# A change to a kernel

A Trainium2 kernel in raw Bass. Each change is traced through the code before it is run; then its result is given, and at the end why.

## The inputs

From the reference program:

~~~python
kernel_name = 'mk_vit_tower_d2_tok_img256_r4_19ad4b'
~~~

The reference program's inputs, by name, type and shape:

~~~text
x: float32 [2, 64, 64, 64]
L0_tok_conv1_w: float32 [16, 64]
L0_tok_conv1_b: float32 [16]
L0_tok_bn_gamma: float32 [16]
L0_tok_bn_beta: float32 [16]
L0_tok_bn_mean: float32 [16]
L0_tok_bn_var: float32 [16]
L0_tok_conv2_w: float32 [9, 16]
L0_tok_conv2_b: float32 [9]
L0_attn_Wq: float32 [64, 64]
L0_attn_bq: float32 [64]
L0_attn_Wk: float32 [64, 64]
L0_attn_bk: float32 [64]
L0_attn_Wv: float32 [64, 64]
L0_attn_bv: float32 [64]
L0_attn_beta: float32 [2]
L0_ffn_Wr: float32 [64, 8]
L0_ffn_W1s: float32 [64, 256]
L0_ffn_b1s: float32 [256]
L0_ffn_W2s: float32 [256, 64]
L0_ffn_b2s: float32 [64]
L0_ffn_W1p: float32 [8, 64, 256]
L0_ffn_b1p: float32 [8, 256]
L0_ffn_W2p: float32 [8, 256, 64]
L0_ffn_b2p: float32 [8, 64]
L1_attn_Wqkv: float32 [64, 192]
L1_attn_bqkv: float32 [192]
L1_ffn_ln1_w: float32 [64]
L1_ffn_ln2_w: float32 [64]
L1_ffn_wq: float32 [64, 64]
L1_ffn_wk: float32 [32, 64]
L1_ffn_wv: float32 [32, 64]
L1_ffn_wo: float32 [64, 64]
L1_ffn_router_w: float32 [8, 64]
L1_ffn_w1: float32 [8, 170, 64]
L1_ffn_w2: float32 [8, 64, 170]
L1_ffn_w3: float32 [8, 170, 64]
~~~

## The kernel

This version passes the check below. Parts that the changes do not touch are left out, as marked.

~~~python
from contextlib import ExitStack
import numpy as np
import concourse.bass as bass
from concourse import mybir
ALU = mybir.AluOpType
ACT = mybir.ActivationFunctionType
F32 = mybir.dt.float32
BF16 = mybir.dt.bfloat16
AX = mybir.AxisListType
P = 128
B = 2
C = 64
S = 64
N = C * S
NT = N // P
T = B * NT
QB = 512
NQ = N // QB
# ... lines 19 to 24 left out
NH, NKV, HD = 4, 2, 16
# ... lines 26 to 33 left out
    def sem(name):
        taken.append(nc.alloc_semaphore(prefix + name))
        return taken[-1]
    return sem
def involution_stage(nc, t, H):
# ... lines 39 to 41 left out
    with ExitStack() as ctx:
        sb = lambda n, s, d=F32: ctx.enter_context(nc.sbuf_tensor(n, s, d))
        ps = lambda n, s, d=F32: ctx.enter_context(nc.psum_tensor(n, s, d))
        sem = stage_semaphores(nc, ctx, "")
        rows = [sb(f"x_rows{i}", [P, B, NT, S + 2]) for i in range(3)]
# ... lines 47 to 58 left out
        zeroed = [sem(f"zeroed{i}") for i in range(3)]
# ... lines 60 to 67 left out
        with nc.Block() as block:
            @block.sync
            def _(sp):
# ... lines 71 to 74 left out
                sp.dma_start(xc[:, 0:N], t["x_chan"][:, 0:N]).then_inc(xc_in[0], 16)
                for im in range(B):
                    for i in (1, 0, 2):
                        if im == 0:
                            sp.wait_ge(zeroed[i], 1)
                        for half_p in range(2):
                            lo, hi = max(0, 1 - i), min(S, S + 1 - i)
                            src = t["x_rows"][half_p * S + lo + i - 1:half_p * S + hi + i - 1, im]
                            sp.dma_start(rows[i][half_p * S + lo:half_p * S + hi, im, :, 1:S + 1],
                                         src).then_inc(rows_in[im], 16)
                    if im == 0:
                        sp.dma_start(xc[:, N:2 * N], t["x_chan"][:, N:2 * N]).then_inc(xc_in[1], 16)
                for im in range(B):
                    sp.wait_ge(wd_ready, (im + 1) * half)
                    sp.dma_start(t["wd_dram"][:, im * N:(im + 1) * N], wd[:, im, :]).then_inc(wd_out, 16)
# ... lines 90 to 130 left out
            def taps(eng, step, prod, t0, t1):
                n = 0
                for im in range(B):
# ... lines 134 to 136 left out
                    for i in range(TAPS):
# ... lines 138 to 142 left out
                        eng.tensor_tensor(acc if i == 0 else prod[:, i % 2, :, :], x, w,
                                          ALU.mult).then_inc(step, 1)
                        n += 1
                        if i:
                            eng.wait_ge(step, n)
                            eng.tensor_tensor(acc, acc, prod[:, i % 2, :, :], ALU.add).then_inc(step, 1)
                            n += 1
            @block.gpsimd
            def _(pool):
                pool.memset(rows[2][:, :, :, :], 0.0).then_inc(zeroed[2], 1)
                taps(pool, g_step, prod_g, DVE_T, NT)
            @block.vector
            def _(dve):
                dve.memset(rows[1][:, :, :, 0:S + 2:S + 1], 0.0).then_inc(zeroed[1], 1)
                dve.memset(rows[0][:, :, :, :], 0.0).then_inc(zeroed[0], 1)
                dve.wait_ge(small_in, 64)
                dve.tensor_scalar(bn[:, 5:6], bn[:, 4:5], 1e-5, None, ALU.add).then_inc(bn_ready, 1)
# ... lines 160 to 163 left out
                dve.tensor_tensor(bn[:, 7:8], bn[:, 0:1], bn[:, 3:4], ALU.subtract).then_inc(bn_ready, 1)
                dve.wait_ge(bn_ready, 4)
                dve.scalar_tensor_tensor(out=bn[:, 7:8], in0=bn[:, 7:8], scalar=bn[:, 6:7], in1=bn[:, 2:3],
                                         op0=ALU.mult, op1=ALU.add).then_inc(bn_ready, 1)
                taps(dve, v_step, prod_v, 0, DVE_T)
def norm_stage(nc, name, H, XT, ident, centred, eps, gain=None, U=None, parts=None):
    turns = U is None
    G = 16
    NG = T // G
    with ExitStack() as ctx:
        sb = lambda n, s, d=F32: ctx.enter_context(nc.sbuf_tensor(name + n, s, d))
        sem = stage_semaphores(nc, ctx, name)
# ... lines 176 to 178 left out
        tr_ps = [ctx.enter_context(nc.psum_tensor(f"{name}tr_ps{i}", [C, G // 4, QB], F32)) for i in range(2)]
# ... lines 180 to 183 left out
        rest = sb("rest", [C, G * P]) if parts else None
        tokens = lambda g: slice(g * G * P, (g + 1) * G * P)
        with nc.Block() as block:
            @block.vector
            def _(dve):
                n = 0
                for g in range(NG + 2 if parts else NG + 1):
                    k = g % 2
                    if g < NG:
                        x = H[:, g * G:(g + 1) * G, :]
                        if centred:
                            dve.tensor_reduce(st[:, 0, k, :], x, AX.X, ALU.add).then_inc(v_step, 1)
                            dve.wait_ge(v_step, n + 1)
                            dve.tensor_scalar(st[:, 0, k, :], st[:, 0, k, :], -1.0 / C, None,
                                              ALU.mult).then_inc(v_step, 1)
# ... lines 199 to 202 left out
                            dve.tensor_tensor(xc[:, k, :, :], x,
                                              st[:, 0, k, :].unsqueeze(2).broadcast_to([P, G, C]),
                                              ALU.add).then_inc(xc_ready, 1)
                    if 0 < g <= NG:
                        k = (g - 1) % 2
                        dve.wait_ge(sq_ready, g)
                        dve.tensor_reduce(st[:, 1, k, :], sq[:, k, :, :], AX.X, ALU.add).then_inc(v_step, 1)
                        dve.wait_ge(v_step, n + 1)
                        dve.tensor_scalar(st[:, 1, k, :], st[:, 1, k, :], 1.0 / C, eps, ALU.mult,
                                          ALU.add).then_inc(var_ready, 1)
# ... lines 213 to 220 left out
                        src = xc[:, k, :, :] if centred else H[:, (g - 1) * G:g * G, :]
                        dst = xc[:, k, :, :] if U is None else U[:, (g - 1) * G:g * G, :]
                        dve.tensor_tensor(dst, src,
                                          st[:, 3, k, :].unsqueeze(2).broadcast_to([P, G, C]),
                                          ALU.mult).then_inc(xn_ready, 1)
                    if parts and g >= 2:
# ... lines 227 to 231 left out
                        dve.scalar_tensor_tensor(
                            out=rest[:, :], in0=tr_ps[m % 2][:, :, :].rearrange("c a q -> c (a q)"),
                            scalar=1.0 if gain is None else gain, in1=hl[0:C, tokens(m)],
                            op0=ALU.mult, op1=ALU.subtract).then_inc(rest_ready, 1)
                        dve.wait_ge(mid_ready, m + 1)
                        dve.tensor_tensor(hl[C:2 * C, tokens(m)], rest[:, :], mh[0:C, tokens(m)],
                                          ALU.subtract).then_inc(low_ready, 1)
            @block.scalar
            def _(act):
                def copy_out(g):
                    act.wait_ge(transposed, g + 1)
                    out = parts[1][0:C, tokens(g)] if parts else XT[:, tokens(g)]
                    src = tr_ps[g % 2][:, :, :].rearrange("c a q -> c (a q)")
                    if gain is None:
                        act.activation(out, src, ACT.Copy).then_inc(xt_ready, 1)
                    else:
                        act.activation(out, src, ACT.Copy, scale=gain).then_inc(xt_ready, 1)
                    if parts:
                        act.wait_ge(rest_ready, g + 1)
                        act.activation(parts[0][0:C, tokens(g)], rest[:, :], ACT.Copy).then_inc(mid_ready, 1)
                for g in range(NG + 1):
                    if g < NG:
# ... lines 254 to 257 left out
                        src = xc[:, g % 2, :, :] if centred else H[:, g * G:(g + 1) * G, :]
                        act.activation(sq[:, g % 2, :, :], src, ACT.Square).then_inc(sq_ready, 1)
# ... lines 260 to 279 left out
M_ROW = 96
class AttentionShape:
    def __init__(self, causal, heads):
        self.causal, self.heads = causal, heads
        self.rows = heads * SUB
# ... lines 285 to 314 left out
    def _schedule(self):
# ... lines 316 to 322 left out
        while f < NQ * SUB:
# ... lines 324 to 340 left out
            at, _, kind = min((max(at, t), order, kind) for at, order, kind in ready)
# ... lines 342 to 390 left out
def attention_core(nc, ctx, name, sh, H, ident, identb, QT, KT, max_operands, V, mask, fin_rhs, ones):
    sb = lambda n, s, d=F32: ctx.enter_context(nc.sbuf_tensor(name + n, s, d))
    ps = lambda n, s, d=F32: ctx.enter_context(nc.psum_tensor(name + n, s, d))
    sem = stage_semaphores(nc, ctx, name + "core_")
    dt = QT.dtype
    heads, rows, halves, mr = sh.heads, sh.rows, sh.halves, sh.m_rows
# ... lines 397 to 401 left out
    max_ps = [ps(f"max_ps{i}", [P, QB]) for i in range(2)]
# ... lines 403 to 405 left out
    mx = sb("mx", [P, rows, NQ])
    nm = sb("nm", [P, 3, rows])
    nm_p = sb("nm_parts", [P, rows, mr], dt)
# ... lines 409 to 418 left out
    total_all = NQ * unit_steps
    v_image = NQ * ((5 if mr > 1 else 0) + SUB)
    f_all, n_all = NQ * SUB, NQ * halves
    turned = fin_ps[0:mr, :] if dt == F32 else fin_ps[0:mr, :].bitcast(BF16)
    def tensor(pe, im):
        turned_before = read_before = 0
        for step, j, i in sh.steps:
            q = sh.order[j]
            if step == "m":
# ... lines 428 to 432 left out
                for a, (qs, ks, k_rows) in enumerate(max_operands):
                    mm = pe.matmul(max_ps[n % 2][:, 0:keys], qs[0:k_rows, h, q0:q0 + P],
                                   ks[0:k_rows, sh.kv(h), c * QB:c * QB + keys], start=(a == 0),
                                   stop=a == len(max_operands) - 1 and not diagonal)
                if diagonal:
                    mm = pe.matmul(max_ps[n % 2][:, keys - P:keys], identb[:, :], mask[:, 0, :],
                                   start=False, stop=True)
                mm.then_inc(max_mm, 1)
            elif step == "u":
# ... lines 442 to 447 left out
                for a, (h, k) in enumerate(pair):
                    mm = pe.matmul(exp_ps[n % 2][:, a, c0:QB], KT[0:k_exp, sh.kv(h), k * P:(k + 1) * P],
                                   QT[0:k_exp, h, q * QB + c0:(q + 1) * QB], start=True, stop=not diagonal)
# ... lines 451 to 454 left out
            elif step == "p":
                pe.wait_ge(exp_done, im * sh.unit_all + sh.unit_first[j] + (i + 1) * PU)
                if i == 0 and j > 0:
                    pe.wait_ge(o_copied, im * NQ + j)
                for u in range(i * PU, (i + 1) * PU):
                    pair, c0, _ = sh.units[j][u]
                    n = sh.unit_first[j] + u
                    for a, (h, k) in enumerate(pair):
                        row = sh.sum_rows * (h if sh.causal else a)
                        mm = pe.matmul(o_ps[row:row + sh.sum_rows, c0:QB], V[:, k, sh.kv(h), :],
# ... lines 465 to 467 left out
            elif step == "n":
                pe.wait_ge(nm_ready, im * NQ + j + 1)
# ... lines 470 to 477 left out
            elif step == "f":
                if i == 0:
                    pe.wait_ge(o_copied, im * NQ + j + 1)
# ... lines 481 to 511 left out
    def vector(dve, im):
# ... lines 513 to 518 left out
        for step, j, i in sh.steps:
            q = sh.order[j]
            if step == "m":
# ... lines 522 to 524 left out
                dve.tensor_reduce(mx[:, h * SUB + s, c:c + 1], max_ps[n % 2][:, 0:keys], AX.X,
                                  ALU.max).then_inc(max_read, 1)
            elif step == "c":
                dve.wait_ge(max_read, im * sh.max_all + sh.max_first[j + 1])
                tiles = mx[:, :, 0:sh.chunks(q)]
                if mr == 1:
                    dve.tensor_reduce(nm_p[:, :, 0], tiles, AX.X, ALU.max, negate=True).then_inc(nm_ready, 1)
                    dve.wait_ge(nm_ready, im * NQ + j + 1)
                else:
                    own_step(dve.tensor_reduce(nm[:, 0, :], tiles, AX.X, ALU.max, negate=True))
                    own_step(dve.tensor_copy(nm_p[:, :, 0], nm[:, 0, :]))
                    own_step(dve.tensor_tensor(nm[:, 1, :], nm[:, 0, :], nm_p[:, :, 0], ALU.subtract))
                    own_step(dve.tensor_copy(nm_p[:, :, 1], nm[:, 1, :]))
                    own_step(dve.tensor_tensor(nm[:, 2, :], nm[:, 1, :], nm_p[:, :, 1], ALU.subtract))
                    dve.tensor_copy(nm_p[:, :, 2], nm[:, 2, :]).then_inc(nm_ready, 1)
            elif step == "n":
                dve.wait_ge(nm_turned, im * n_all + j * halves + i + 1)
                hs = slice(i * heads // halves, (i + 1) * heads // halves)
                dve.tensor_copy(QT[M_ROW:M_ROW + mr, hs, q * QB:(q + 1) * QB],
                                turned[:, 0:per * P].rearrange("m (h t) -> m h t", t=QB)
                                ).then_inc(nm_rows, 1)
            elif step == "f":
# ... lines 547 to 550 left out
                if heads == 1:
                    h_tile = H[:, bass.ds(im * NT + (q * SUB + i), 1), :]
                    dve.scalar_tensor_tensor(out=h_tile, in0=fin[:, :, 0:C], scalar=rec[:, 0:1], in1=h_tile,
                                             op0=ALU.mult, op1=ALU.add).then_inc(fin_read, 1)
                else:
                    dve.wait_ge(head_step, (im * f_all + n + 1) * 3)
                    dve.tensor_tensor(scaled[:, n % 2, :, :], fin[:, :, 0:C],
                                      rec[:, :].unsqueeze(2).broadcast_to([P, heads, C]),
                                      ALU.mult).then_inc(fin_read, 1)
    def heads_onto_h(pool, im):
        for step, j, i in sh.steps:
# ... lines 562 to 568 left out
            pool.tensor_tensor(tile[:, 0:2, :], tile[:, 0:2, :], tile[:, 2:4, :], ALU.add).then_inc(head_step, 1)
            pool.wait_ge(head_step, count(1))
            pool.tensor_tensor(tile[:, 0, :], tile[:, 0, :], tile[:, 1, :], ALU.add).then_inc(head_step, 1)
            pool.wait_ge(head_step, count(2))
            pool.tensor_tensor(h_tile, h_tile, tile[:, 0:1, :], ALU.add).then_inc(head_step, 1)
            pool.wait_ge(head_step, count(3))
    def sum_of_units(pool, im):
        for step, j, i in sh.steps:
# ... lines 577 to 581 left out
            if i == 1:
                if j >= 2:
                    pool.wait_ge(fin_mm, im * f_all + (j - 1) * SUB)
                pool.tensor_tensor(block_sum, probs[:, (n - 1) % NP, :, :], probs[:, n % NP, :, :],
                                   ALU.add).then_inc(total_step, 1)
            else:
                pool.wait_ge(total_step, im * total_all + j * unit_steps + i - 1)
                pool.tensor_tensor(block_sum, block_sum, probs[:, n % NP, :, :], ALU.add).then_inc(total_step, 1)
    return tensor, scalar, vector, sum_of_units if heads == 1 else heads_onto_h, head_step, exp_ps, max_ps
def attention0_stage(nc, t, H, XT, ident, identb):
    sh = AttentionShape(causal=False, heads=1)
    with ExitStack() as ctx:
        sb = lambda n, s, d=F32: ctx.enter_context(nc.sbuf_tensor("at0_" + n, s, d))
        sem = stage_semaphores(nc, ctx, "at0_")
        QT, KT = sb("QT", [P, 1, N]), sb("KT", [P, 1, N])
# ... lines 597 to 603 stand in the diff
        w = sb("wqkv", [C, 3 * C])
        bias = sb("bias", [P, 2])
        beta = sb("beta", [P, 1])
        bv = sb("bias_v", [P, C])
        tensor, scalar, vector, sum_of_units, _, exp_ps, max_ps = attention_core(
            nc, ctx, "at0_", sh, H, ident, identb, QT, KT,
            [(QM[0], KM[0], P), (QM[1], KM[1], C + 16)], V, None, fin_rhs[:, :], ones[:, :])
# ... lines 611 to 617 stand in the diff
        with nc.Block() as block:
            @block.sync
            def _(sp):
                for im in range(B):
                    if im:
                        sp.wait_ge(v_mm, im * VG)
                    sp.dma_start(xb[:, :], XT[:, im * N:(im + 1) * N]).then_inc(x_in, 16)
                    if im == 0:
                        sp.dma_start(w[:, :], t["at0_w"]).then_inc(w_in, 16)
# ... lines 627 to 662 stand in the diff
                        if c >= 2:
                            pe.wait_ge(k_high, im * NQ + c - 1)
                            pe.wait_ge(q_ready, im * NQ + c - 1)
# ... lines 666 to 679 stand in the diff
                    pe.wait_ge(q_copy, im * NQ + NQ)
# ... lines 681 to 690 stand in the diff
                        cols = slice(c * QB, (c + 1) * QB)
                        keys = exp_ps[c % 2][C:2 * C, 0, :]
                        act.activation(KT[0:C, 0, cols], keys, ACT.Identity, bias=bias[C:2 * C, 1:2]).then_inc(k_ready, 1)
                        act.activation(KM[0][C:2 * C, 0, cols], keys, ACT.Identity,
                                       bias=bias[C:2 * C, 1:2]).then_inc(k_high, 1)
                        act.activation(QM[0][0:C, 0, cols], QT[0:C, 0, cols], ACT.Copy).then_inc(q_high, 1)
                        act.activation(QM[1][0:C, 0, cols], QT[0:C, 0, cols], ACT.Copy).then_inc(q_copy, 1)
                    scalar(act, im)
            def split(dve, im, c):
                cols = slice(c * QB, (c + 1) * QB)
                dve.wait_ge(k_ready, im * NQ + c + 1)
                dve.tensor_copy(KM[0][0:C, 0, cols], KT[0:C, 0, cols]).then_inc(k_split, 1)
                dve.wait_ge(q_high, im * NQ + c + 1)
                dve.tensor_tensor(QM[0][C:2 * C, 0, cols], QT[0:C, 0, cols], QM[0][0:C, 0, cols],
                                  ALU.subtract).then_inc(q_split, 1)
# ... lines 706 to 723 stand in the diff
                        dve.wait_ge(qk_mm, im * NQ + c + 1)
                        dve.tensor_scalar(QT[0:C, 0, cols], exp_ps[c % 2][0:C, 0, :],
# ... lines 726 to 738 stand in the diff
    HQK = NH + NKV
    GT = 8
    NG = NT // GT
    with ExitStack() as ctx:
        sb = lambda n, s, d=F32: ctx.enter_context(nc.sbuf_tensor("at1_" + n, s, d))
        sem = stage_semaphores(nc, ctx, "at1_")
        QT, KT = sb("QT", [P, NH, N], BF16), sb("KT", [P, NKV, N], BF16)
        V = sb("V", [P, NT, NKV, 32])
        xb = sb("x_image", [C, 2, GT * P])
        w = sb("wqkv", [C, P])
        wo = sb("wo", [P, NH * (C + 1)])
        mask = sb("mask", [P, 2, P], BF16)
        cos, sin = sb("cos", [P, NT, HD // 2]), sb("sin", [P, NT, HD // 2])
        qk = sb("qk", [P, GT, HQK, HD])
        rot = sb("rot", [P, GT, HQK, HD])
# ... lines 754 to 756 left out
        tensor, scalar, vector, heads_onto_h, head_step, exp_ps, max_ps = attention_core(
            nc, ctx, "at1_", sh, U, ident, identb, QT, KT, [(QT, KT, M_ROW)], V, mask, wo[:, :], None)
        w_in, x_in, filled = sem("w_in"), [sem("x_in0"), sem("x_in1")], sem("filled")
        qkv_mm, qk_ready, v_ready, rope = sem("qkv_mm"), sem("qk_ready"), sem("v_ready"), sem("rope")
# ... lines 761 to 764 left out
        TURN = [(QA, QT, slice(0, 2), lambda: exp_ps[0][:, 0, :]), (QA, QT, slice(2, 4), lambda: exp_ps[0][:, 1, :]),
                (KA, KT, slice(0, 2), lambda: exp_ps[1][:, 0, :])]
# ... lines 767 to 770 left out
        def spread(copy, slots, dst, src_heads, done):
            for p, slots_of_part in enumerate(slots):
                for s in slots_of_part:
                    ins = copy(dst[:, :, :, s, :], part[:, p, :, src_heads, :])
            ins.then_inc(done, 1)
        with nc.Block() as block:
            @block.sync
            def _(sp):
                for n in range(B * NG):
                    if n >= 2:
                        sp.wait_ge(qkv_mm, (n - 1) * CG)
                    sp.dma_start(xb[:, n % 2, :], XT[:, n * GT * P:(n + 1) * GT * P]).then_inc(x_in[n % 2], 16)
                    if n == 0:
                        for dst, src in loads:
                            sp.dma_start(dst, src).then_inc(w_in, 16)
            @block.gpsimd
            def _(pool):
                pool.memset(V[:, :, :, HD:32], 0.0).then_inc(filled, 1)
                pool.wait_ge(filled, 1)
                pool.memset(V[:, :, :, HD:HD + 1], 1.0).then_inc(filled, 1)
                pool.wait_ge(filled, 2)
                pool.memset(KT[M_ROW:M_ROW + sh.m_rows, :, :], 1.0).then_inc(filled, 1)
                pool.wait_ge(filled, 3)
                with pool.Fori(0, B) as im:
                    heads_onto_h(pool, im)
# ... lines 796 to 802 stand in the diff
                        for c in range(g * CG, (g + 1) * CG):
                            if c >= 2:
                                pe.wait_ge(qk_ready, im * NG * CG + (c - 1))
                                pe.wait_ge(v_ready, im * NG * CG + (c - 1))
                            for i in range(SUB):
                                k = (c % CG) * SUB + i
                                mm = pe.matmul(max_ps[c % 2][:, i * P:(i + 1) * P],
                                               xb[:, g % 2, k * P:(k + 1) * P], w[:, :], start=True, stop=True)
                            mm.then_inc(qkv_mm, 1)
                    project(0)
                    for g in range(NG):
                        if g + 1 < NG:
                            project(g + 1)
                        pe.wait_ge(qa_ready, im * NG + g + 1)
                        pe.wait_ge(ka_ready, im * NG + g + 1)
                        for c in range(g * CG, (g + 1) * CG):
                            for part_no, (src, _, heads, bank) in enumerate(TURN):
                                n = c * len(TURN) + part_no
                                if n >= len(TURN):
                                    pe.wait_ge(turned_out, im * TURNS + n - len(TURN) + 1)
                                for h in range(2):
                                    for i in range(SUB):
                                        mm = pe.transpose(
                                            bank().bitcast(BF16)[0:M_ROW, (h * SUB + i) * P:(h * SUB + i + 1) * P],
                                            src[:, (c % CG) * SUB + i, heads.start + h, :, :]
                                            .rearrange("p s d -> p (s d)"), identb[:, :])
# ... lines 829 to 834 stand in the diff
                with act.Fori(0, B) as im:
                    def projected_out(g):
                        for c in range(g * CG, (g + 1) * CG):
                            act.wait_ge(qkv_mm, im * NG * CG + (c + 1))
                            src = max_ps[c % 2][:, :].rearrange("p (i h d) -> p i h d", i=SUB, d=HD)
                            tiles = slice((c % CG) * SUB, (c % CG + 1) * SUB)
                            act.activation(qk[:, tiles, 0:NH, :], src[:, :, 0:NH, :], ACT.Copy, scale=HD ** -0.5)
                            act.activation(qk[:, tiles, NH:HQK, :], src[:, :, NH:HQK, :],
                                           ACT.Copy).then_inc(qk_ready, 1)
                            act.activation(V[:, c * SUB:(c + 1) * SUB, :, 0:HD],
                                           src[:, :, HQK:HQK + NKV, :], ACT.Copy).then_inc(v_ready, 1)
                    projected_out(0)
                    for g in range(NG):
                        act.wait_ge(parts_ready, im * NG + g + 1)
                        if g + 1 < NG:
# ... lines 850 to 853 left out
                        for c in range(g * CG, (g + 1) * CG):
                            for part_no, (_, dst, heads, bank) in enumerate(TURN):
                                act.wait_ge(turned, im * TURNS + c * len(TURN) + part_no + 1)
                                act.activation(dst[0:M_ROW, heads, c * QB:(c + 1) * QB],
                                               bank().bitcast(BF16)[0:M_ROW, :]
# ... lines 859 to 861 left out
            def _(dve):
                dve.wait_ge(w_in, 16 * len(loads))
                half = HD // 2
                dve.sem_inc(head_step, 6)
                with dve.Fori(0, B) as im:
                    for g in range(NG):
                        dve.wait_ge(qk_ready, im * NG * CG + (g + 1) * CG)
                        tiles = slice(g * GT, (g + 1) * GT)
                        table = lambda x: x[:, tiles, :].unsqueeze(2).broadcast_to([P, GT, HQK, half])
# ... lines 871 to 878 left out
                        step(dve.tensor_tensor(rlo, lo, table(cos), ALU.mult))
                        step(dve.tensor_tensor(tmp[:, :, :, :], hi, table(sin), ALU.mult))
                        step(dve.tensor_tensor(rlo, rlo, tmp[:, :, :, :], ALU.subtract))
                        step(dve.tensor_tensor(rhi, hi, table(cos), ALU.mult))
                        step(dve.tensor_tensor(tmp[:, :, :, :], lo, table(sin), ALU.mult))
                        step(dve.tensor_tensor(rhi, rhi, tmp[:, :, :, :], ALU.add))
# ... lines 885 to 889 left out
                        step(dve.tensor_tensor(r, r, part[:, 0, :, :, :], ALU.subtract))
                        step(dve.tensor_copy(part[:, 1, :, :, :], r))
                        step(dve.tensor_tensor(r, r, part[:, 1, :, :, :], ALU.subtract))
# ... lines 893 to 898 left out
def split_weights_stage(nc, name, sets):
    with ExitStack() as ctx:
        sem = stage_semaphores(nc, ctx, name)
        most = max(src.shape[1] for src, _ in sets)
        whole = ctx.enter_context(nc.sbuf_tensor(name + "w_whole", [2 * C, len(sets), most], F32))
        rest = ctx.enter_context(nc.sbuf_tensor(name + "w_rest", [2 * C, len(sets), most], F32))
        loaded = [sem(f"w_loaded{n}") for n in range(len(sets))]
        high, left, middle, low = sem("w_high"), sem("w_left"), sem("w_middle"), sem("w_low")
        upper, lower = slice(0, C), slice(C, 2 * C)
        with nc.Block() as block:
            @block.sync
            def _(sp):
                for n, (src, _) in enumerate(sets):
                    for rows in (upper, lower):
                        sp.dma_start(whole[rows, n, 0:src.shape[1]], src).then_inc(loaded[n], 16)
            @block.scalar
            def _(act):
                for n, (src, (hh, mm, lh)) in enumerate(sets):
                    k = src.shape[1]
                    act.wait_ge(loaded[n], 32)
                    act.activation(hh[:, 0:k], whole[:, n, 0:k], ACT.Copy).then_inc(high, 1)
                for n, (src, (hh, mm, lh)) in enumerate(sets):
                    k = src.shape[1]
                    act.wait_ge(left, n + 1)
                    act.activation(mm[:, 0:k], rest[:, n, 0:k], ACT.Copy).then_inc(middle, 1)
                act.wait_ge(middle, len(sets))
            @block.vector
            def _(dve):
                for n, (src, (hh, mm, lh)) in enumerate(sets):
                    k = src.shape[1]
                    dve.wait_ge(high, n + 1)
                    dve.tensor_tensor(rest[:, n, 0:k], whole[:, n, 0:k], hh[:, 0:k],
                                      ALU.subtract).then_inc(left, 1)
                    dve.tensor_copy(lh[lower, 0:k], hh[lower, 0:k]).then_inc(low, 1)
                for n, (src, (hh, mm, lh)) in enumerate(sets):
                    k = src.shape[1]
                    dve.wait_ge(middle, n + 1)
                    dve.tensor_tensor(lh[upper, 0:k], rest[upper, n, 0:k], mm[upper, 0:k],
                                      ALU.subtract).then_inc(low, 1)
                dve.wait_ge(low, 2 * len(sets))
def hidden_plan(experts, size):
    plan, blocks = [], 0
    for k in range(-(-experts * size // P)):
        touched = range(k * P // size, min(experts, -(-(k + 1) * P // size)))
        plan.append([(e, blocks + i, e * size >= k * P, (e + 1) * size <= (k + 1) * P)
                     for i, e in enumerate(touched)])
        blocks += len(touched)
    return plan, blocks
def moe_stage(nc, name, t, H, parts, ident, size, shared, gated, denom_eps):
# ... lines 948 to 953 left out
    with ExitStack() as ctx:
        sb = lambda n, s, d=F32: ctx.enter_context(nc.sbuf_tensor(name + n, s, d))
        ps = lambda n, s, d=F32: ctx.enter_context(nc.psum_tensor(name + n, s, d))
        sem = stage_semaphores(nc, ctx, name)
# ... lines 958 to 977 left out
        rank_in, w_in, logits_mm = sem("rank_in"), sem("w_in"), sem("logits_mm")
# ... lines 979 to 989 left out
        with nc.Block() as block:
            @block.sync
            def _(sp):
                sp.dma_start(rank[:, :], t["rank"].broadcast_to([P, NE])).then_inc(rank_in, 16)
                for dst, src in loads:
                    sp.dma_start(dst, t[name + src]).then_inc(w_in, 16)
# ... lines 996 to 1001 left out
            def _(pe):
# ... lines 1003 to 1008 left out
                pe.wait_ge(w_in, 16 * len(loads))
# ... lines 1010 to 1019 left out
                with pe.Fori(0, NB) as nb:
                    def up_products(k):
                        if k >= UP:
                            pe.wait_ge(hid_ready, nb * HT + k - UP + 1)
                        for a, w in enumerate([w1, w3] if gated else [w1]):
# ... lines 1025 to 1086 left out
            def _(pool):
                with pool.Fori(0, NB) as nb:
# ... lines 1089 to 1091 left out
                    pool.tensor_tensor(w(0, 4), w(0, 4), w(4, 4), ALU.add).then_inc(mix_step, 1)
                    pool.wait_ge(mix_step, nb * last_mix + 2)
                    pool.tensor_tensor(w(0, 2), w(0, 2), w(2, 2), ALU.add).then_inc(mix_step, 1)
                    pool.wait_ge(mix_step, nb * last_mix + 3)
                    pool.tensor_tensor(weighted[:, :, 0, :], weighted[:, :, 0, :], weighted[:, :, 1, :],
                                       ALU.add).then_inc(mix_step, 1)
                    pool.wait_ge(mix_step, nb * last_mix + 4)
                    if shared:
                        pool.wait_ge(sh_read, nb + 2)
                        pool.tensor_tensor(weighted[:, :, 0, :], weighted[:, :, 0, :], shared_out[:, :, :],
                                           ALU.add).then_inc(mix_step, 1)
                        pool.wait_ge(mix_step, nb * last_mix + 5)
                    pool.tensor_tensor(H[:, blk, :], H[:, blk, :], weighted[:, :, 0, :],
                                       ALU.add).then_inc(mix_step, 1)
            @block.vector
            def _(dve):
# ... lines 1108 to 1151 left out
                with dve.Fori(0, NB) as nb:
                    if gated:
                        for k in range(HT):
                            dve.wait_ge(act_done, nb * HT + k + 1)
                            hidden_free(dve, nb, k)
                            dve.tensor_tensor(hid[:, k % HB, :], act_out[:, k % 2, :], up[k % UP][:, 1, :],
                                              ALU.mult).then_inc(hid_ready, 1)
# ... lines 1159 to 1162 left out
                    for s in range(SUB):
                        dve.wait_ge(down_done, nb * SUB + s + 1)
                        dve.tensor_tensor(weighted[:, s, :, :], down[s][:, :, :],
                                          gate[:, bass.ds(nb * SUB + s, 1), 0:NE]
                                          .rearrange("p t e -> p (t e)").unsqueeze(2)
                                          .broadcast_to([P, NE, C]), ALU.mult).then_inc(down_read, 1)
def linear_attention_stage(nc, t, H, XT):
    NBL = 2 * NQ
    with ExitStack() as ctx:
        sb = lambda n, s, d=F32: ctx.enter_context(nc.sbuf_tensor("lin_" + n, s, d))
        ps = lambda n, s, d=F32: ctx.enter_context(nc.psum_tensor("lin_" + n, s, d))
        sem = stage_semaphores(nc, ctx, "lin_")
# ... lines 1175 to 1188 left out
        w_in, proj, q_ready, k_ready, kv_ready, kd_ready, qd_ready = (
            sem(n) for n in ("w_in", "proj", "q_ready", "k_ready", "kv_ready", "kd_ready", "qd_ready"))
        scored, pr_ready, st_mm, st_ready, out_mm, out_read, zeroed = (
            sem(n) for n in ("scored", "pr_ready", "st_mm", "st_ready", "out_mm", "out_read", "zeroed"))
        loads = [(w[:, :], t["lin_w"]), (b_qk[:, :], t["lin_b_qk"]), (b_kv[:, :], t["lin_b_kv"].broadcast_to([P, 2 * C])),
                 (decay[:, :], t["lin_decay"]), (q_decay[:, :], t["lin_q_decay"].broadcast_to([C, P])),
                 (k_decay[:, :], t["lin_k_decay"])]
        first = lambda n: (n % B) * N + (n // B) * QB
        with nc.Block() as block:
            @block.sync
            def _(sp):
                for dst, src in loads:
                    sp.dma_start(dst, src).then_inc(w_in, 16)
            @block.tensor
            def _(pe):
                pe.wait_ge(w_in, 16 * len(loads))
# ... lines 1205 to 1246 left out
            def _(act):
                act.wait_ge(w_in, 16 * len(loads))
# ... lines 1249 to 1261 left out
            def _(dve):
                dve.memset(state[:, :, 0, :], 0.0).then_inc(zeroed, 1)
                dve.wait_ge(zeroed, 1)
                dve.wait_ge(w_in, 16 * len(loads))
                for n in range(NBL + 2):
                    if n < NBL:
# ... lines 1268 to 1270 left out
                        dve.tensor_scalar(q_t[:, n % BUFS, :], qk_ps[0:C, n % 2, :], b_qk[0:C, :], C ** -0.5, ALU.add,
                                          ALU.mult).then_inc(q_ready, 1)
                        dve.tensor_tensor(kv[:, n % BUFS, :, :], kv_ps[:, n % 2, :, :],
                                          b_kv[:, :].unsqueeze(1).broadcast_to([P, SUB, 2 * C]),
                                          ALU.add).then_inc(kv_ready, 1)
                        dve.wait_ge(q_ready, n + 1)
                        dve.tensor_tensor(qd_t[:, n % BUFS, :].rearrange("c (i q) -> c i q", i=SUB),
                                          q_t[:, n % BUFS, :].rearrange("c (i q) -> c i q", i=SUB),
                                          q_decay[:, :].unsqueeze(1).broadcast_to([C, SUB, P]),
                                          ALU.mult).then_inc(qd_ready, 1)
                    if 1 <= n <= NBL:
# ... lines 1282 to 1285 left out
                        dve.tensor_tensor(pr[:, m % 2, :, :], sc_ps[:, :, :],
                                          decay[:, :].unsqueeze(1).broadcast_to([P, SUB, P]),
                                          ALU.mult).then_inc(pr_ready, 1)
                        dve.wait_ge(st_mm, m + 1)
                        for i in range(SUB):
                            c = (m // B) * SUB + i
                            ins = dve.scalar_tensor_tensor(out=state[:, m % B, c + 1, :], in0=state[:, m % B, c, :],
                                                           scalar=float(ALPHA ** P), in1=st_ps[:, i, :],
                                                           op0=ALU.mult, op1=ALU.add)
                            if i < SUB - 1:
                                ins.then_inc(zeroed, 1)
                                dve.wait_ge(zeroed, m * (SUB - 1) + i + 2)
                        ins.then_inc(st_ready, 1)
                    if n >= 2:
# ... lines 1300 to 1302 left out
                        dve.tensor_tensor(H[:, tile:tile + SUB, :], H[:, tile:tile + SUB, :], out_ps[:, :, :],
                                          ALU.add).then_inc(out_read, 1)
def tower(nc, t, out, stages=99, only=None):
    with ExitStack() as ctx:
        sb = lambda n, s, d=F32: ctx.enter_context(nc.sbuf_tensor(n, s, d))
        H = sb("H", [P, T, C])
# ... lines 1309 to 1352 left out
def final_stages(nc, t, H, ident, identb, out):
    flat = lambda x: x[:, :, :].rearrange("p t f -> p (t f)")
    with ExitStack() as ctx:
        U = ctx.enter_context(nc.sbuf_tensor("U", [P, T, C], F32))
        gains = ctx.enter_context(nc.sbuf_tensor("gains", [C, 2], F32))
        gains_in, h_out, h_in, summed, u_out = (
            ctx.enter_context(nc.semaphore(n)) for n in ("gains_in", "h_out", "h_in", "summed", "u_out"))
# ... lines 1360 to 1373 left out
            norm_stage(nc, "rms2_", U, None, ident, False, 1e-6, gain=gains[:, 1:2], parts=XT)
            moe_stage(nc, "moe1_", t, U, XT, ident, F1, 0, True, 1e-9)
        with nc.Block() as block:
            @block.sync
            def _(sp):
                sp.dma_start(flat(H), t["h_dram"]).then_inc(h_in, 16)
                sp.wait_ge(summed, 1)
                sp.dma_start(out, flat(U)).then_inc(u_out, 16)
                sp.wait_ge(u_out, 16)
            @block.vector
            def _(dve):
                dve.wait_ge(h_in, 16)
                dve.tensor_tensor(flat(U), flat(U), flat(H), ALU.add).then_inc(summed, 1)
def bias_table():
# ... lines 1388 to 1393 stand in the diff
    return {"lin_decay": np.where(between >= 0, ALPHA ** np.maximum(between, 0), 0.0).astype(np.float32),
            "lin_q_decay": (ALPHA ** (n + 1)).astype(np.float32)[None],
            "lin_k_decay": (ALPHA ** (P - 1 - n)).astype(np.float32)[:, None]}
def rotary_tables():
    inv = 1.0 / 10000.0 ** (np.arange(0, HD, 2, dtype=np.float32) / HD)
    angle = np.outer(np.arange(N, dtype=np.float32), inv).reshape(NT, P, HD // 2).transpose(1, 0, 2)
    return {"at1_cos": np.cos(angle), "at1_sin": np.sin(angle)}
def causal_masks():
    n = np.arange(P)
    after = (n[None, :] > n[:, None]) * np.float32(NEG)
    return np.stack([after, after.T], 1).astype(mybir.dt.np(BF16))
def output_rows(wo):
    a = np.zeros((NH, 32, NH, C + 1), np.float32)
    for h in range(NH):
        a[h, :HD, h, :C] = wo[:, h * HD:(h + 1) * HD].T
        a[h, HD, h, C] = 1
    return a.reshape(P, NH * (C + 1))
def joined_units(w):
    w = w.reshape(C, -1)
    return np.pad(w, ((0, 0), (0, -w.shape[1] % P)))
def expert_rows(w2):
    plan, blocks = hidden_plan(*w2.shape[:2])
    a = np.zeros((blocks, P, C), np.float32)
    for k, tile in enumerate(plan):
        for e, n, _, _ in tile:
            first, last = max(e * w2.shape[1], k * P), min((e + 1) * w2.shape[1], (k + 1) * P)
            a[n, first - k * P:last - k * P] = w2[e, first - e * w2.shape[1]:last - e * w2.shape[1]]
    return a.transpose(1, 0, 2)
def layouts(i):
    f = lambda n: np.asarray(i[n])
    x = f("x")
    a = {
        "x_rows": x.reshape(B, NT, 2, S, S).transpose(2, 3, 0, 1, 4),
        "x_chan": x.reshape(B, C, N).transpose(1, 0, 2).reshape(C, B * N),
        "conv1T": f("L0_tok_conv1_w").T,
        "conv2T": f("L0_tok_conv2_w").T,
        "bn": np.stack([f("L0_tok_conv1_b"), f("L0_tok_bn_gamma"), f("L0_tok_bn_beta"),
                        f("L0_tok_bn_mean"), f("L0_tok_bn_var")], 1),
        "conv2_b": f("L0_tok_conv2_b")[:, None],
        "ident": np.eye(P, dtype=np.float32),
# ... lines 1434 to 1441 stand in the diff
        "moe0_w2": expert_rows(np.concatenate([f("L0_ffn_W2s")[None], f("L0_ffn_W2p")])),
        "moe0_b1": np.concatenate([f("L0_ffn_b1s")[None], f("L0_ffn_b1p")]).reshape(-1, P).T,
        "moe0_b2": np.concatenate([f("L0_ffn_b2p"), f("L0_ffn_b2s")[None]]),
        "lin_w": f("L1_attn_Wqkv"),
        "lin_b_qk": f("L1_attn_bqkv")[:2 * C, None],
        "lin_b_kv": f("L1_attn_bqkv")[None, C:],
        **decay_tables(),
        "gains": np.stack([f("L1_ffn_ln1_w"), f("L1_ffn_ln2_w")], 1),
        "at1_w": np.concatenate([f("L1_ffn_wq"), f("L1_ffn_wk"), f("L1_ffn_wv")]).T,
        "at1_wo": output_rows(f("L1_ffn_wo")),
        **rotary_tables(),
        "causal_mask": causal_masks(),
        "moe1_router": f("L1_ffn_router_w").T,
        "moe1_w1": joined_units(f("L1_ffn_w1").transpose(2, 0, 1)),
# ... lines 1456 to 1458 left out
    a["x_rows"] = a["x_rows"].reshape(P, B, NT, S)
    return {k: np.ascontiguousarray(v) for k, v in a.items()}
def kernel(**inputs):
# ... lines 1462 to 1465 left out
    t = {n: nc.dram_tensor(n + "_dram", a.shape, mybir.dt.from_np(a.dtype), kind="ExternalInput").ap()
         for n, a in arrays.items()}
    t["h_dram"] = nc.dram_tensor("h_scratch", (P, T * C), F32, kind="Internal").ap()
    t["wd_dram"] = nc.dram_tensor("wd_scratch", (TAPS, B * N), F32, kind="Internal").ap()
    out = nc.dram_tensor("out_0_dram", (P, T * C), F32, kind="ExternalOutput").ap()
# ... lines 1471 to 1473 left out
    return got.reshape(P, B, NT, C).transpose(1, 2, 0, 3).reshape(B, N, C)
~~~

## The check

Each version is built for the chip and then run in the instruction-level simulator with its race detector on. The run must end, and the outputs must be finite and agree with the reference within bounds. A version can fail by a data race, a semaphore race, a deadlock, NaN or inf, wrong values, a read of memory that it has not written, or a refusal by the build. The simulator fills memory that was never written with NaN and refuses most reads of bytes that still belong to an earlier tile.

## Change 1, to the kernel above

~~~diff
--- before.py
+++ after.py
@@ -597,7 +597,9 @@
         V = sb("V", [P, NT, 1, C])
         QM = [sb(f"q_max{i}", [P, 1, N], BF16) for i in range(2)]
         KM = [sb(f"k_max{i}", [P, 1, N], BF16) for i in range(2)]
-        table_low = [sb(f"table_low{i}", [P, N], BF16) for i in range(2)]
+        table = sb("table", [P, N // (P // 4)])
+        rest = sb("table_rest", [P, N // (P // 4)])
+        high, low = (sb(n, [P, N // (P // 4)], BF16) for n in ("table_high", "table_low"))
         fin_rhs = sb("ident_twice", [P, C])
         ones = sb("ones", [P, 1])
         xb = sb("x_image", [C, N])
@@ -611,7 +613,10 @@
         w_in, x_in, zeroed, table_in = sem("w_in"), sem("x_in"), sem("zeroed"), sem("table_in")
         qk_mm, k_ready, q_ready, v_mm, v_ready = (sem("qk_mm"), sem("k_ready"), sem("q_ready"),
                                                   sem("v_mm"), sem("v_ready"))
-        beta_ready, table_high, table_done = sem("beta_ready"), sem("table_high"), sem("table_done")
+        table_step, q_rows_in, k_rows_in = sem("table_step"), sem("q_rows_in"), sem("k_rows_in")
+        folded_out = sem("folded_out")
+        scratch = [nc.dram_tensor("at0_" + n, (P, N // (P // 4)), d, kind="Internal").ap()
+                   for n, d in (("bias_rows", F32), ("bias_high", BF16), ("bias_low", BF16))]
         k_high, q_high, q_split, k_split = sem("k_high"), sem("q_high"), sem("q_split"), sem("k_split")
         q_copy = sem("q_copy")
         VG = NT // 8
@@ -627,36 +632,28 @@
                         for half in (0, C):
                             sp.dma_start(bias[half:half + C, :], t["at0_b"]).then_inc(w_in, 16)
                             sp.dma_start(fin_rhs[half:half + C, :], t["ident"][0:C, 0:C]).then_inc(w_in, 16)
-                        sp.dma_start(beta[C:C + 4, :], t["at0_beta"]).then_inc(w_in, 16)
+                        sp.dma_start(beta[:, :], t["at0_beta"]).then_inc(table_in, 16)
+                        sp.dma_start(table[:, :], t["at0_table"]).then_inc(table_in, 16)
                         sp.dma_start(bv[:, :], t["at0_bv"].broadcast_to([P, C])).then_inc(w_in, 16)
-                        sp.wait_ge(zeroed, 2)
-                        sp.dma_start(QT[C:C + 4, 0, :], t["at0_table"]).then_inc(table_in, 16)
-                        sp.dma_start(KT[C:C + 4, 0, :], t["at0_table"]).then_inc(table_in, 16)
-                        sp.wait_ge(table_high, 4)
-                        rows = lambda x, i: x[C + 4 * i:C + 4 * i + 4, :]
-                        q_rows, k_rows = QM[1][:, 0, :], KM[1][:, 0, :]
-                        for dst, src in ((rows(q_rows, 1), rows(q_rows, 0)), (rows(q_rows, 2), table_low[0][C:C + 4, :]),
-                                         (rows(q_rows, 3), table_low[0][C:C + 4, :]),
-                                         (rows(k_rows, 1), table_low[1][C:C + 4, :]), (rows(k_rows, 2), rows(k_rows, 0)),
-                                         (rows(k_rows, 3), table_low[1][C:C + 4, :])):
-                            sp.dma_start(dst, src).then_inc(table_done, 16)
+                        sp.dma_start(KT[C:M_ROW + 1, 0, :], t["at0_k_rows"]).then_inc(k_rows_in, 16)
+                        sp.dma_start(KM[1][C:C + 16, 0, :], t["at0_k_parts"]).then_inc(k_rows_in, 16)
+                        sp.wait_ge(table_step, 4)
+                        for src, dst in zip((table, high, low), scratch):
+                            sp.dma_start(dst, src[:, :]).then_inc(folded_out, 16)
+                        sp.wait_ge(folded_out, 16 * 3)
+                        sp.wait_ge(zeroed, 1)
+                        for dst, row, src in ((QT, 0, 0), (QM[1], 0, 1), (QM[1], 4, 1), (QM[1], 8, 2), (QM[1], 12, 2)):
+                            sp.dma_start(dst[C + row:C + row + 4, 0, :],
+                                         scratch[src].rearrange("(r c) n -> r (c n)", r=4)).then_inc(q_rows_in, 16)
             @block.gpsimd
             def _(pool):
                 pool.memset(QT[C:M_ROW, 0, :], 0.0).then_inc(zeroed, 1)
-                pool.wait_ge(zeroed, 1)
-                pool.memset(KT[C:M_ROW, 0, :], 0.0).then_inc(zeroed, 1)
-                pool.wait_ge(zeroed, 2)
-                pool.memset(KT[M_ROW:M_ROW + 1, 0, :], 1.0).then_inc(zeroed, 1)
-                pool.wait_ge(zeroed, 3)
                 pool.memset(ones[:, :], 1.0).then_inc(zeroed, 1)
                 with pool.Fori(0, B) as im:
                     sum_of_units(pool, im)
             @block.tensor
             def _(pe):
-                pe.wait_ge(w_in, 16 * 7)
-                pe.wait_ge(zeroed, 4)
-                pe.wait_ge(beta_ready, 1)
-                pe.wait_ge(table_done, 16 * 6)
+                pe.wait_ge(w_in, 16 * 6)
                 with pe.Fori(0, B) as im:
                     pe.wait_ge(x_in, im * 16 + 16)
                     for c in range(NQ):
@@ -666,14 +663,15 @@
                         x = xb[:, c * QB:(c + 1) * QB]
                         pe.matmul(exp_ps[c % 2][:, 0, :], w[:, 0:2 * C], x, start=True,
                                   stop=True).then_inc(qk_mm, 1)
-                    for g in range(VG):
-                        if g >= 2:
-                            pe.wait_ge(v_ready, im * VG + g - 1)
-                        for k in range(8):
-                            j = g * 8 + k
-                            mm = pe.matmul(max_ps[g % 2][:, k * C:(k + 1) * C], xb[:, j * P:(j + 1) * P],
-                                           w[:, 2 * C:3 * C], start=True, stop=True)
-                        mm.then_inc(v_mm, 1)
+                        if c % 2:
+                            g = c // 2
+                            if g >= 2:
+                                pe.wait_ge(v_ready, im * VG + g - 1)
+                            for k in range(8):
+                                j = g * 8 + k
+                                mm = pe.matmul(max_ps[g % 2][:, k * C:(k + 1) * C], xb[:, j * P:(j + 1) * P],
+                                               w[:, 2 * C:3 * C], start=True, stop=True)
+                            mm.then_inc(v_mm, 1)
                     pe.wait_ge(k_ready, im * NQ + NQ)
                     pe.wait_ge(q_ready, im * NQ + NQ)
                     pe.wait_ge(k_high, im * NQ + NQ)
@@ -681,10 +679,13 @@
                     pe.wait_ge(q_split, im * NQ + NQ)
                     pe.wait_ge(k_split, im * 2 * NQ + 2 * NQ)
                     pe.wait_ge(v_ready, im * VG + VG)
+                    pe.wait_ge(zeroed, 2)
+                    pe.wait_ge(q_rows_in, 16 * 5)
+                    pe.wait_ge(k_rows_in, 16 * 2)
                     tensor(pe, im)
             @block.scalar
             def _(act):
-                act.wait_ge(w_in, 16 * 7)
+                act.wait_ge(w_in, 16 * 6)
                 with act.Fori(0, B) as im:
                     for c in range(NQ):
                         act.wait_ge(q_ready, im * NQ + c + 1)
@@ -706,18 +707,23 @@
                 dve.wait_ge(k_split, im * 2 * NQ + 2 * c + 1)
                 dve.tensor_tensor(KM[1][0:C, 0, cols], KT[0:C, 0, cols], KM[0][0:C, 0, cols],
                                   ALU.subtract).then_inc(k_split, 1)
+            def values_out(dve, im, g):
+                dve.wait_ge(v_mm, im * VG + g + 1)
+                dve.tensor_tensor(V[:, g * 8:(g + 1) * 8, 0, 0:C],
+                                  max_ps[g % 2][:, :].rearrange("p (k c) -> p k c", c=C),
+                                  bv[:, :].unsqueeze(1).broadcast_to([P, 8, C]),
+                                  ALU.add).then_inc(v_ready, 1)
             @block.vector
             def _(dve):
                 dve.wait_ge(table_in, 32)
-                dve.wait_ge(w_in, 16 * 7)
-                dve.tensor_scalar(QT[C:C + 4, 0, :], QT[C:C + 4, 0, :], beta[C:C + 4, 0:1], None,
-                                  ALU.mult).then_inc(beta_ready, 1)
-                dve.wait_ge(beta_ready, 1)
-                for i, (high, whole) in enumerate(((QM[1], QT), (KM[1], KT))):
-                    dve.tensor_copy(high[C:C + 4, 0, :], whole[C:C + 4, 0, :]).then_inc(table_high, 1)
-                    dve.wait_ge(table_high, 2 * i + 1)
-                    dve.tensor_tensor(table_low[i][C:C + 4, :], whole[C:C + 4, 0, :], high[C:C + 4, 0, :],
-                                      ALU.subtract).then_inc(table_high, 1)
+                dve.tensor_scalar(table[:, :], table[:, :], beta[:, 0:1], None, ALU.mult).then_inc(table_step, 1)
+                dve.wait_ge(table_step, 1)
+                dve.tensor_copy(high[:, :], table[:, :]).then_inc(table_step, 1)
+                dve.wait_ge(table_step, 2)
+                dve.tensor_tensor(rest[:, :], table[:, :], high[:, :], ALU.subtract).then_inc(table_step, 1)
+                dve.wait_ge(table_step, 3)
+                dve.tensor_copy(low[:, :], rest[:, :]).then_inc(table_step, 1)
+                dve.wait_ge(w_in, 16 * 6)
                 with dve.Fori(0, B) as im:
                     for c in range(NQ):
                         cols = slice(c * QB, (c + 1) * QB)
@@ -726,13 +732,9 @@
                                           bias[0:C, 0:1], C ** -0.5, ALU.add, ALU.mult).then_inc(q_ready, 1)
                         if c:
                             split(dve, im, c - 1)
+                        if c % 2 == 0 and c or c == NQ - 1:
+                            values_out(dve, im, (c - 1) // 2)
                     split(dve, im, NQ - 1)
-                    for g in range(VG):
-                        dve.wait_ge(v_mm, im * VG + g + 1)
-                        dve.tensor_tensor(V[:, g * 8:(g + 1) * 8, 0, 0:C],
-                                          max_ps[g % 2][:, :].rearrange("p (k c) -> p k c", c=C),
-                                          bv[:, :].unsqueeze(1).broadcast_to([P, 8, C]),
-                                          ALU.add).then_inc(v_ready, 1)
                     vector(dve, im)
 def attention1_stage(nc, t, U, XT, ident, identb):
     sh = AttentionShape(causal=True, heads=NH)
@@ -796,7 +798,6 @@
             @block.tensor
             def _(pe):
                 pe.wait_ge(w_in, 16 * len(loads))
-                pe.wait_ge(filled, 3)
                 with pe.Fori(0, B) as im:
                     def project(g):
                         pe.wait_ge(x_in[g % 2], (im * (NG // 2) + g // 2) * 16 + 16)
@@ -829,6 +830,7 @@
                                 mm.then_inc(turned, 1)
                     pe.wait_ge(turned_out, im * TURNS + TURNS)
                     pe.wait_ge(v_ready, im * NG * CG + NG * CG)
+                    pe.wait_ge(filled, 3)
                     tensor(pe, im)
             @block.scalar
             def _(act):
@@ -1388,6 +1390,14 @@
     n = np.arange(N, dtype=np.float64)
     return np.stack([f(2 * np.pi * n / period) for period in (24.0, 720.0) for f in (np.cos, np.sin)]
                     ).astype(np.float32)
+def key_bias_rows():
+    table = bias_table()
+    low_type = mybir.dt.np(BF16)
+    high = table.astype(low_type)
+    low = (table - high.astype(np.float32)).astype(low_type)
+    rows = np.zeros((M_ROW + 1 - C, N), np.float32)
+    rows[0:4], rows[-1] = table, 1
+    return {"at0_k_rows": rows, "at0_k_parts": np.concatenate([high, low, high, low])}
 def decay_tables():
     n = np.arange(P, dtype=np.float64)
     between = n[None, :] - n[:, None]
@@ -1434,8 +1444,9 @@
         "at0_w": np.concatenate([f("L0_attn_Wq").T, f("L0_attn_Wk").T, f("L0_attn_Wv").T], 1),
         "at0_b": np.stack([f("L0_attn_bq"), f("L0_attn_bk")], 1),
         "at0_bv": f("L0_attn_bv")[None],
-        "at0_beta": np.repeat(f("L0_attn_beta"), 2)[:, None],
-        "at0_table": bias_table(),
+        "at0_beta": np.repeat(f("L0_attn_beta"), P // 2)[:, None],
+        "at0_table": bias_table().reshape(P, -1),
+        **key_bias_rows(),
         "rank": np.arange(NE, 0, -1, dtype=np.float32)[None],
         "moe0_router": f("L0_ffn_Wr"),
         "moe0_w1": joined_units(np.concatenate([f("L0_ffn_W1s")[None], f("L0_ffn_W1p")]).transpose(1, 0, 2)),
~~~

### Trace

1. Hunks in order.
- H1: `table_low[0..1]` give way to `table`, `rest` (F32) and `high`, `low` (BF16), each [128, 128], since N // (P // 4) = 4096 / 32.
- H2: semaphores `table_step`, `q_rows_in`, `k_rows_in`, `folded_out`; three DRAM `scratch` tensors (128, 128).
- H3: SP loads `beta`, `table` on `table_in`, key rows on `k_rows_in`, bounces `table/high/low` through `scratch` into QT and QM[1]. Pool keeps two memsets. PE waits `w_in` 96.
- H4: V matmuls move into the `c` loop at odd c, g = c // 2; `max_ps[g % 2]`, `v_mm`, `v_ready`.
- H5: PE waits on `zeroed`, `q_rows_in`, `k_rows_in` before `tensor`; ACT waits `w_in` 96.
- H6: `values_out`; new DVE table chain.
- H7: `values_out` called inside the DVE `c` loop.
- H8, H9: attention1 `filled` wait moves before `tensor`.
- H10, H11: host arrays `at0_k_rows`, `at0_k_parts`, `at0_beta`, `at0_table`.

2. Constants and space. NT = 32, NQ = 8, VG = 4. SBUF shrinks: 2 × 8 KiB leave, 512 + 512 + 256 + 256 bytes arrive.

3. `w_in`. Increments: `w`, `bias` twice, `fin_rhs` twice, `bv`: six DMAs, 96. Every wait is `16 * 6`, the full count. `table_in` has two DMAs and `dve.wait_ge(table_in, 32)`. `k_rows_in` has two, wait 32. `folded_out` three, wait 48. `q_rows_in` five, wait 80. No partial DMA count is waited on among these.

4. Host shapes. `beta` is [128, 1]; the old `np.repeat(beta, 2)` filled 4 rows, so beta has 2 values and `np.repeat(..., 64)` gives 128. `bias_table().reshape(P, -1)` puts table row r on partitions 32r..32r+31, so rows 0, 1 get beta[0] and rows 2, 3 get beta[1], as the old repeat gave. `at0_k_rows` is (33, N) against `KT[C:M_ROW + 1]`, 33 partitions: table, zeros, ones. `at0_k_parts` is 16 rows of BF16 into BF16 `KM[1][C:C + 16]`, order high, low, high, low; the old order was high, low, copy of high, low. No cast is asked of an SP DMA.

5. DVE table chain. Each of four steps waits on `table_step` 1, 2, 3 before reading the previous result; SP waits for 4 before storing. `rest` is written by the subtract before `tensor_copy(low, rest)`; both subtract inputs start at partition 0. The store to `scratch` is followed by `sp.wait_ge(folded_out, 16 * 3)` before the reload, the wait that the Trainium skill, "DMA: Bandwidth & Descriptors", requires for a DMA reading another's output. `"(r c) n -> r (c n)"` with r = 4 gives [4, 4096], undoing the reshape. QM[1] rows become high, high, low, low, matching the old order; dtypes F32→QT, BF16→QM[1] agree.

6. `zeroed`. Does `sp.wait_ge(zeroed, 1)` know which memset fired? The pool code is now:
`pool.memset(QT[C:M_ROW, 0, :], 0.0).then_inc(zeroed, 1)`
`pool.memset(ones[:, :], 1.0).then_inc(zeroed, 1)`
The removed block took `pool.wait_ge(zeroed, 1)`, 2 and 3 with it, so both increments can be in flight together. The QT memset covers partitions 64..95 (cores 4, 5) with 4096 elements; `ones` is one element per partition on all cores. The Trainium skill, "GPSIMD Engine Reference", says an instruction completes when all eight cores are done and each core takes the next instruction after finishing its share of the previous one; cores 4 and 5 therefore reach `ones` only after their QT share. Both increments come from one engine in that order, so value 1 is the QT memset on that reading. It is the weakest closure in the diff: the SP DMA overwrites `QT[64:68]`, which that memset writes. PE's `pe.wait_ge(zeroed, 2)` is the full count, and `tensor` reads QT rows 64..96 and `ones` after it.

7. PE loop, im = 0. c=0: qk (qk_mm 1). c=1: qk, V g=0 into `max_ps[0]` (v_mm 1). c=3: g=1 into `max_ps[1]`. c=5: g=2, `pe.wait_ge(v_ready, 1)`, `max_ps[0]`. c=7: g=3, `v_ready` ≥ 2, `max_ps[1]`. j runs 0..31, `xb` columns up to 4096, all under the `x_in` wait.

8. DVE condition. `c % 2 == 0 and c or c == NQ - 1` parses as `(c % 2 == 0 and c) or c == 7`: true at c = 2, 4, 6, 7, with g = (c−1)//2 = 0, 1, 2, 3. Four calls, each V group written once, `v_ready` reaches 4 per image, equal to `im * VG + VG`.

9. Cycle check. DVE c=2 needs v_mm 1, issued at PE c=1 without waits on DVE. PE c=5 needs `v_ready` 1 from DVE c=2, which needs qk_mm 3 and `split(1)` (ACT c=1). PE c=6 needs `q_ready` 5 and `k_high` 5: DVE c=4 gives `q_ready` 5 before its `values_out(1)`. PE c=7 needs `q_ready` 6 and `v_ready` 2, from DVE c=5 and c=4. DVE c=6 needs v_mm 3 (PE c=5); DVE c=7 needs v_mm 4 (PE c=7). Every wait points backwards. DVE's first loop entry follows the table chain, which depends only on early SP loads; SP's second `xb` load waits `v_mm` 4, which depends on nothing later in SP's stream.

10. PSUM banks. PE writes `max_ps[0]` for g=2 only after `v_ready` 1, the read of g=0; `max_ps[1]` for g=3 after `v_ready` 2. DVE reads g while PE writes g+1 into the other tile, each 512 F32, one bank. `exp_ps` handling is unchanged.

11. Second image. `xb` is reloaded after `sp.wait_ge(v_mm, im * VG)` = 4; the g=3 V matmuls follow the c=7 qk matmul, and matmuls complete in program order (the Trainium skill, "TensorE: Matmul & The Clock Gate"), so all `xb` readers are done. PE's g=0 write into `max_ps[0]` now comes earlier, at c=1, where no PE wait of the `c` loop applies yet. It needs DVE's last `max_ps` read of image 0 finished. In `tensor`, step "n" has `pe.wait_ge(nm_ready, im * NQ + j + 1)`, and `nm_ready` follows `dve.wait_ge(max_read, ...)`; for the last j this covers all reads. DVE's write of V group 0 waits v_mm 5, a matmul issued after every matmul of `tensor(pe, 0)` that reads V, so in-order completion covers it.

12. Early access to QT/KT/KM rows. Before `tensor`, ACT and DVE touch rows 0..63 of QT, KT, QM[1], KM[1] and all of QM[0], KM[0]; the DMAs write rows 64 upward of QT, KT, QM[1], KM[1]. The partitions are disjoint. `bias` and `bv` are read after `w_in` 96 on both engines. The repeated waits at im = 1 are on final values.

13. attention1. `filled` guards `V[..., HD:32]` and `KT[M_ROW:...]`. PE's `project` and transposes read `xb`, `w`, QA/KA and `identb`; V and KT are read in `tensor`, now behind `pe.wait_ge(filled, 3)`. ACT writes `V[..., 0:HD]` and `KT[0:M_ROW]`, disjoint from the memsets. The lines that declare and fill QA, KA are left out.

14. Weighing. Counts, shapes, bank reuse and the wait graph all hold. The riskiest new access is the SP DMA into `QT[64:68]` over the pool memset, closed by `sp.wait_ge(zeroed, 1)` with both increments from one engine in order; were that wait judged ambiguous, the failure would be a semaphore race. Next is the earlier `max_ps[0]` write in image 1, closed by the `nm_ready` wait. The version is expected to pass.

Verdict before the run: it passes the check (chance of passing: 72 in 100).

### Result

The version failed with a data race.

~~~text
RaceCondition: Serialization hazard (Pool instruction with Q7 core 0 writing SBUF partitions 64-79 then Pool instruction with Q7 core 4 writing SBUF partitions 64-79): the earlier instruction is Pool instruction #41 and engine Pool is only synchronized with Pool instructions through #40 when the current instruction issues; two Q7 cores both reading, or both writing, the same 16 SBUF partitions at the same time can corrupt data and hang the Pool engine (seen on trn2 hardware). Make the Pool engine wait for the earlier instruction's completion before it issues the current one.
Earlier instruction:
I-663 :  PL Memset out=[dt.float32@at0_QT_set+262144:[[4096, 32], [1, 4096]]] mode=Const constant=0  update:S[at0_zeroed]++1
Current instruction:
I-664 :  PL Memset out=[dt.float32@at0_ones_set:[[1, 128], [1, 1]]] mode=Const constant=1065353216  update:S[at0_zeroed]++1
~~~

## Trying a fix

The message sets Q7 core 0 of Pool instruction #41, memset I-663 on `QT[C:M_ROW, 0, :]`, against core 4 of memset I-664 on `ones`; both write partitions 64-79. Cores count from the operand's start partition: the 32-partition QT memset starts at 64, so core 0 has 64-79, while `ones` starts at 0, so core 4 has 64-79. Step 6 gave QT cores 4 and 5; idle core 4 may start `ones` while core 0 still writes. The change deleted `pool.wait_ge(zeroed, 1)` along with the KT memsets; Pool is synchronized only through #40. A repair can make Pool await the QT memset's completion before `ones`. Restoring that one wait does so without the old KT memsets. The printed attention1 memsets keep their waits.

~~~diff
--- before.py
+++ after.py
@@ -649,4 +649,5 @@
             def _(pool):
                 pool.memset(QT[C:M_ROW, 0, :], 0.0).then_inc(zeroed, 1)
+                pool.wait_ge(zeroed, 1)
                 pool.memset(ones[:, :], 1.0).then_inc(zeroed, 1)
                 with pool.Fori(0, B) as im:
~~~

The wait separates the two memsets, and `sp.wait_ge(zeroed, 1)` still names the QT memset. Totals stay at 2, and the QT memset waits on nothing here, so no cycle arises. The remaining risk is a fault the first stop hid: the DRAM bounce, the earlier `max_ps` writes in the second image, or attention1's later `filled` wait. Those look closed, so passing is likely. Chance of passing: 82 in 100.

The patched version passed the check.

The run confirms that the restored wait clears the reported overlap and that no other fault hid behind it in this check; the patched version was not run on a chip. It cures the fault: Pool now issues the `ones` memset only after the QT memset has completed. It gives up only the overlap of those two memsets, and the rest of the change stays. The printed code shows no other place to mend.

## Why change 1 failed

The deciding rule comes from the message: two Q7 cores must not both read, or both write, the same 16 SBUF partitions at the same time, and here even writes to different tensors count.

Consecutive Pool instructions are no barrier between the cores, as the page cited in step 6 also says.

In the passing kernel a wait followed each of the first three memsets, with `pool.wait_ge(zeroed, 3)` just before `ones`.

The message says that the overlap can corrupt data and hang the Pool engine, as seen on trn2 hardware; this version was not run on a chip.

The trace in hindsight. Step 6 stood on the two lines and noted that both "can be in flight together", then closed with "cores 4 and 5 therefore reach `ones` only after their QT share". It assumed that core k always has partitions 16k..16k+15, while the cores of a Pool compute instruction are counted from the operand's start partition. It asked only which increment satisfies `sp.wait_ge(zeroed, 1)`, never whether two different cores could then write the same partitions.

The printed code showed a wait between every consecutive pair of pool memsets, in attention0 (`zeroed` 1, 2, 3) and attention1 (`filled` 1, 2), though most pairs write disjoint bytes. That pattern pointed to an ordering need beyond byte overlap.

Step 14 named the first memset, but only for the SP DMA over it, and forecast a semaphore race as the fallback. Its claim that the wait graph holds is false by the one missing Pool wait. The counts in step 3 (96, 32, 48, 80) and the groups g = 0..3 in step 8 hold, and the patched version leaves those lines unchanged.

To carry over. When a change removes waits between Pool compute instructions, check each pair left with no completion wait between them whose partition ranges overlap but start at different partitions, as 64..95 and 0..127 did here. If both read, or both write, the shared partitions, the Pool engine must wait for the earlier one's completion before it issues the later one.
